# Relational graph layers, then edge-filtered messages summed per node and normalised

A Trainium2 kernel in raw Bass, and a series of changes to it. Each change is traced through the code, then its result is given.

The kernel runs three relational graph layers over 400000 edges and then an edge-filtered message layer whose results are summed per node. In `message_pass` the 625 groups of 640 edges are walked as 125 iterations of five slots: SP loads edge attributes and windows, TensorE transposes and multiplies, ScalarE copies PSUM results to SBUF and applies `ACT.Silu`, VectorE forms the messages, and GpSimd scatters them into `bucketed`. TensorE runs one slot ahead: `body` issues `hidden` and `spread_window` for a slot, then `turn` and `turn_onehot` for the next slot, then `filt`. Each engine has its own stream, so explicit semaphores such as `attr_turned`, `attr_t_ready`, `onehot_turned` and `onehot_t_ready` order every hand-over of a PSUM bank.

## The inputs

The reference program's inputs, by name, type and shape:

~~~text
x: float32 [12500, 64]
src: int32 [400000]
dst: int32 [400000]
edge_attr_64: float32 [400000, 64]
edge_type_16: int32 [400000]
L0_gnn_W: float32 [3, 16, 64, 64]
L0_gnn_W_root: float32 [3, 64, 64]
L0_gnn_bias: float32 [3, 64]
L1_gnn_Wf1: float32 [64, 64]
L1_gnn_bf1: float32 [64]
L1_gnn_Wf2: float32 [64, 64]
L1_gnn_bf2: float32 [64]
L1_gnn_Wl: float32 [64, 64]
L1_gnn_bl: float32 [64]
L1_gnn_gamma: float32 [64]
L1_gnn_beta: float32 [64]
~~~

## The kernel

This version passes the check below. Parts that the changes do not touch are left out, as marked.

~~~python
import concourse.bass as bass
from concourse import mybir
from contextlib import ExitStack
P = 128
N, D, R, E = 12500, 64, 16, 400000
LAYERS = 3
EPS = 1e-5
TILES = -(-N // P)
NP = TILES * P
FULL = N // P
REST = N - FULL * P
C = 5
GE = C * P
NG = E // GE
SLOTS = 5
ITERS = NG // SLOTS
GB = 125
NB = NG // GB
W = 64
ROUNDS = NP // W
BASE_MAX = NP - W
BK = -(-N // P)
NSG = NG + BK
SITER = 3
DM = D + 1
ZR = 64
ZB = GE // ZR
FAR = 100000.0
BANK = 512
# ... lines 30 to 32 left out
ALU = mybir.AluOpType
ACT = mybir.ActivationFunctionType
AX = mybir.AxisListType
def gnn_program(nc, x, src, dst, edge_attr, edge_type, w_rel, w_root, bias,
                wf1, bf1, wf2, bf2, wl, bl, gamma, beta, out):
    table = nc.dram_tensor("rel_table", (NP * R, D), F32, kind="Internal").ap()
    wxh = nc.dram_tensor("wxh_table", (NP, D), F32, kind="Internal").ap()
    dst_main = nc.dram_tensor("dst_main", (P, NG * C), F32, kind="Internal").ap()
    dst_missed = nc.dram_tensor("dst_missed", (P, NG * C), F32, kind="Internal").ap()
    base_main = nc.dram_tensor("base_main", (1, NG), I32, kind="Internal").ap()
    base_missed = nc.dram_tensor("base_missed", (1, NG), I32, kind="Internal").ap()
    dst_idx = nc.dram_tensor("dst_idx", (P, NG * C), I32, kind="Internal").ap()
    bucketed = nc.dram_tensor("bucketed", (NSG * GE, DM), F32, kind="Internal").ap()
    ctx = ExitStack()
    with ctx:
        def sb(name, shape, dt=F32):
            return ctx.enter_context(nc.sbuf_tensor(name, shape, dt))
        def sem(name):
            return ctx.enter_context(nc.semaphore(name))
# ... lines 52 to 71 left out
        part = sb("part", [P, 1])
        ident = sb("ident", [P, P])
        ones = sb("ones", [P, P])
        before = sb("before", [P, P])
# ... lines 76 to 119 left out
        ps = ctx.enter_context(nc.psum_tensor("ps", [P, 8 * BANK], F32))
        def bank(b, width=BANK):
            return ps[:, b * BANK:b * BANK + width]
        dve_step = sem("dve_step")
# ... lines 124 to 181 left out
                def _(pool):
                    pool.dma_reset(range(sem_nums[0], sem_nums[-1] + 1))
                    pool.sem_clear(range(sem_nums[0], sem_nums[-1] + 1))
# ... lines 185 to 197 left out
        with nc.Block() as block:
# ... lines 199 to 215 left out
            def _(pool):
                nc.gpsimd.iota(iota_i[:, :], pattern=[[1, P]], base=0, channel_multiplier=0).then_inc(iota_done, 1)
                nc.gpsimd.iota(part_i[:, :], pattern=[[0, 1]], base=0, channel_multiplier=1).then_inc(iota_done, 1)
            @block.vector
            def _(dve):
                nc.vector.memset(ones[:, :], 1.0)
                nc.vector.memset(feat[D:D + 1, :, :], 1.0)
                nc.vector.memset(hid_t[D:D + 1, :], 1.0)
                dve.wait_ge(iota_done, 2)
                nc.vector.tensor_copy(iota_b[:, :], iota_i[:, 0:W])
                nc.vector.tensor_copy(iota[:, :], iota_i[:, :])
                link(dve, nc.vector.tensor_copy(part[:, :], part_i[:, :]))
                nc.vector.tensor_scalar(ident[:, :], iota[:, :], part[:, 0:1], None, ALU.is_equal)
                nc.vector.tensor_scalar(before[:, :], iota[:, :], part[:, 0:1], None, ALU.is_gt)
                nc.vector.tensor_scalar(before_b[:, :], iota[:, :], part[:, 0:1], None, ALU.is_gt)
                nc.vector.memset(ones_b[:, :], 1.0)
        with nc.Block() as block:
            @block.vector
            def _(dve):
                nc.vector.tensor_copy(dst_rows, raw[:, 0].rearrange("q b e -> q (b e)"))
                nc.vector.tensor_scalar(base[:, :], base[:, :], float(BASE_MAX), None, ALU.min).then_inc(dve_step, 1)
                steps[0] += 1
                link(dve, nc.vector.tensor_scalar(idx_rows, raw[:, 1].rearrange("q b e -> q (b e)"),
                                                  float(R), None, ALU.mult))
                nc.vector.tensor_tensor(idx_rows, idx_rows, raw[:, 2].rearrange("q b e -> q (b e)"), ALU.add)
                nc.vector.tensor_copy(base_f[:, :], base[:, :])
                nc.vector.memset(base_b[:, :], -W)
        turned = sem("turned")
        untangled = sem("untangled")
        with nc.Block() as block:
            @block.tensor
            def _(pe):
                nc.tensor.matmul(bank(7), ones[0:1, :], base_f[:, 0:BANK], start=True, stop=True)
                nc.tensor.matmul(bank(6, NG - BANK), ones[0:1, :], base_f[:, BANK:NG], start=True, stop=True)
                for k, w in enumerate((wl_t, wf1_t, wf2_t)):
                    ins = nc.tensor.transpose(ps[0:D, 5 * BANK + k * D:5 * BANK + (k + 1) * D], wraw[:, k, :],
                                              ident[0:D, 0:D])
                ins.then_inc(turned, 1)
                n = 0
                for rows_f in (dst_rows, idx_rows):
                    v = rows_f.rearrange("q (b p c) -> q b p c", b=NB, c=C)
                    for b in range(NB):
                        for c in range(C):
                            if n >= 4:
                                pe.wait_ge(untangled, 1 + n - 3)
                            nc.tensor.transpose(bank(n % 4, GB), v[:, b, :, c], ident[0:GB, 0:GB]).then_inc(turned, 1)
                            n += 1
            @block.vector
            def _(dve):
# ... lines 265 to 269 left out
                for to in (norm, idx):
                    v = to[:, :].rearrange("p (b g c) -> p b g c", b=NB, c=C)
                    for b in range(NB):
                        for c in range(C):
                            dve.wait_ge(turned, n + 2)
                            nc.vector.tensor_copy(v[:, b, :, c], bank(n % 4, GB)).then_inc(untangled, 1)
                            n += 1
                dve.wait_ge(untangled, n + 1)
                dv = norm[:, :].rearrange("p (g c) -> p g c", c=C)
                lv = dstloc[:, :].rearrange("p (g c) -> p g c", c=C)
                nc.vector.tensor_tensor(lv[:, 0:BANK, :], dv[:, 0:BANK, :],
                                        bank(7).unsqueeze(2).to_broadcast([P, BANK, C]), ALU.subtract)
                link(dve, nc.vector.tensor_tensor(lv[:, BANK:NG, :], dv[:, BANK:NG, :],
                                                  bank(6, NG - BANK).unsqueeze(2).to_broadcast([P, NG - BANK, C]),
                                                  ALU.subtract))
                sc = wide[:, 0:NG * C]
# ... lines 286 to 299 left out
        with nc.Block() as block:
            @block.tensor
            def _(pe):
                nc.tensor.matmul(ps[0:1, 0:1], miss[:, :], ones[:, 0:1], start=True, stop=True).then_inc(missed, 1)
            @block.vector
            def _(dve):
                dve.wait_ge(missed, 1)
                nc.vector.tensor_copy(miss_i[:, :], ps[0:1, 0:1])
            @block.sync
            def _(sp):
                sp.dma_start(dst_main, dstloc[:, :]).then_inc(stored, 16)
                sp.dma_start(dst_missed, norm[:, :]).then_inc(stored, 16)
                sp.dma_start(base_main, base[:, :]).then_inc(stored, 16)
                sp.dma_start(dst_idx, wide[:, 2 * NG * C:3 * NG * C].bitcast(I32)).then_inc(stored, 16)
                sp.dma_start(base_missed, base_b[:, :]).then_inc(stored, 16)
                sp.wait_ge(stored, 80)
# ... lines 316 to 328 left out
        def count_pass():
            with nc.Block() as block:
                @block.vector
                def _(dve):
                    def operands(i, s):
                        make_onehot(i, s, True)
                        make_types(i, s, types_b).then_inc(types_ready, 1)
                    def body(i, last):
                        for s in range(SLOTS):
                            if s + 1 < SLOTS:
                                operands(i, s + 1)
                            elif not last:
                                operands(i + 1, 0)
                            n = i * SLOTS + s
                            at = cnt[:, bass.ds(window(dve, i, s), W)]
                            dve.wait_ge(sum_ready, n + 1)
                            dve.wait_ge(sum_taken, n + 2)
                            nc.vector.tensor_tensor(at, at, ps[0:R, s * BANK:s * BANK + W], ALU.add).then_inc(sum_taken, 1)
                    dve.sem_inc(sum_taken, 2)
                    operands(0, 0)
                    with dve.Fori(0, ITERS - 1) as i:
                        body(i, False)
                    body(ITERS - 1, True)
                    dve.wait_ge(sum_taken, NG + 2)
                @block.tensor
                def _(pe):
                    with pe.Fori(0, ITERS) as i:
                        for s in range(SLOTS):
                            pe.wait_ge(types_ready, i * SLOTS + s + 1)
                            for c in range(C):
                                ins = nc.tensor.matmul(ps[0:R, s * BANK:s * BANK + W], types_b[:, s, c, :],
                                                       onehot_b[:, s, c * W:(c + 1) * W],
                                                       start=(c == 0), stop=(c == C - 1))
                            ins.then_inc(sum_ready, 1)
            clear_pass_sems()
        zeros = x1[:, :, :].rearrange("p t d -> p (t d)")[:, 0:ZR * DM]
        blocks = bucketed.rearrange("(b r) f -> b (r f)", r=ZR)
        def gather_rows(block, frm, zero_first=False):
            @block.gpsimd
            def _(pool):
                if zero_first:
# ... lines 370 to 374 left out
                    pool.wait_ge(zeroed, 16 * ZB)
                with pool.Fori(0, ITERS) as i:
                    for s in range(SLOTS):
                        pool.wait_ge(idx_ready[s], i * 16 + 16)
# ... lines 379 to 402 left out
        def layer_pass(layer, first_round):
# ... lines 404 to 406 left out
            with nc.Block() as block:
                @block.sync
                def _(sp):
                    if rank:
                        for j in range(ZB):
                            sp.dma_start(blocks[(NG + 1) * ZB:(NSG - 1) * ZB, :].rearrange(
                                "(g j) x -> j g x", j=ZB)[j], zeros[0:BK - 2, :]).then_inc(static_zeroed, 16)
                        sp.dma_start(blocks[(NSG - 1) * ZB:NSG * ZB, :], zeros[0:ZB, :]).then_inc(static_zeroed, 16)
                    with sp.Fori(0, ITERS) as i:
                        for s in range(SLOTS):
                            feed_idx(sp, i, s)
                gather_rows(block, table, zero_first=rank)
                @block.scalar
                def _(act):
                    if first_layer:
                        with act.Fori(0, ITERS) as i:
                            for s in range(SLOTS):
                                act.wait_ge(types_turned, i * SLOTS + s + 1)
                                nc.scalar.copy(types_t[:, :, :].rearrange("r c p -> r (c p)"),
                                               ps[0:R, 2 * BANK:2 * BANK + GE]).then_inc(types_t_ready, 1)
                @block.vector
                def _(dve):
                    dve.sem_inc(sum_taken, SLOTS)
                    dve.sem_inc(filled_done, 1)
                    with dve.Fori(0, ITERS) as i:
                        for s in range(SLOTS):
                            n = i * SLOTS + s
# ... lines 434 to 436 left out
                            if count or rank:
                                make_buckets(dve, i, s)
                            make_onehot(i, s, False).then_inc(onehot_made, 1)
                            if first_layer:
                                dve.wait_ge(norms_ready, n + 1)
# ... lines 442 to 457 left out
                            if rank:
                                dve.wait_ge(filled_done, n + 1)
                                nc.vector.tensor_tensor(place[:, :, :], bank(6, C * BK).rearrange(
                                    "p (c b) -> p c b", c=C), filled[:, :].unsqueeze(1).to_broadcast([P, C, BK]),
                                    ALU.add).then_inc(place_step, 1)
# ... lines 463 to 470 left out
                            if count or rank:
                                dve.wait_ge(filled_done, n + 1)
                                nc.vector.tensor_tensor(filled[:, :], filled[:, :], bank(7, BK),
                                                        ALU.add).then_inc(filled_done, 1)
                            add_sum(dve, i, s, agg[:, bass.ds(window(dve, i, s), W)])
                    dve.wait_ge(sum_taken, NG + SLOTS)
                @block.tensor
                def _(pe):
                    with pe.Fori(0, ITERS) as i:
                        for s in range(SLOTS):
                            n = i * SLOTS + s
                            if count or rank:
                                pe.wait_ge(bucket_ready, n + 1)
                                pe.wait_ge(filled_done, n + 1)
                                if rank:
                                    nc.tensor.matmul(bank(6, C * BK), before_b[:, :], bucket_b[:, :, :].rearrange(
                                        "p c b -> p (c b)"), start=True, stop=False)
                                    for c in range(C - 1):
                                        nc.tensor.matmul(bank(6, C * BK)[:, (c + 1) * BK:C * BK].rearrange(
                                            "p (c b) -> p c b", b=BK), ones_b[:, :], bucket_b[:, c:c + 1, :].to_broadcast(
                                            [P, C - 1 - c, BK]), start=False, stop=(c == C - 2))
                                for c in range(C):
                                    ins = nc.tensor.matmul(bank(7, BK), ones_b[:, :], bucket_b[:, c, :],
                                                           start=(c == 0), stop=(c == C - 1))
                                ins.then_inc(bucket_sums, 1)
                            if first_layer:
                                pe.wait_ge(types_ready, n + 1)
                                for c in range(C):
                                    ins = nc.tensor.transpose(ps[0:R, 2 * BANK + c * P:2 * BANK + (c + 1) * P],
                                                              types[:, s, c, :], ident[:, :])
                                ins.then_inc(types_turned, 1)
                                at = cnt[:, bass.ds(window(pe, i, s), W)]
                                pe.wait_ge(types_t_ready, n + 1)
                                for c in range(C):
                                    ins = nc.tensor.matmul(ps[:, BANK + c * W:BANK + (c + 1) * W], types_t[:, c, :], at,
                                                           start=True, stop=True)
                                ins.then_inc(norms_ready, 1)
                            pe.wait_ge(weights_ready, n + 1)
# ... lines 509 to 515 left out
        def message_pass(windowed):
            with nc.Block() as block:
                @block.sync
                def _(sp):
                    av = edge_attr.rearrange("(g p c) d -> g p (c d)", p=P, c=C)
                    def body(i, first):
                        for s in range(SLOTS):
                            n = i * SLOTS + s
                            if windowed:
                                row = window(sp, i, s)
                            if not first:
                                sp.wait_ge(scattered[s], i * (16 * C))
                            sp.dma_start(attr[:, s, :, :].rearrange("p c d -> p (c d)"),
                                         av[bass.ds(n, 1), :, :].rearrange("o p f -> p (o f)")
                                         ).then_inc(attr_ready[s], 16)
                            if windowed:
                                sp.dma_start(window_in[:, s, :], wxh[bass.ds(row, W), :]).then_inc(window_ready[s], 16)
                            else:
                                sp.dma_start(idx_ring[:, s, :], dst_idx[:, chunk_cols(i, s)]).then_inc(idx_ready[s], 16)
                            sp.dma_start(slot_ring[:, s, :], etf[:, chunk_cols(i, s)].bitcast(I32)
                                         ).then_inc(slots_ready[s], 16)
                    body(0, True)
                    with sp.Fori(1, ITERS) as i:
                        body(i, False)
                    for s in range(SLOTS):
                        sp.wait_ge(scattered[s], ITERS * 16 * C)
                @block.gpsimd
                def _(pool):
                    def gather(i, s):
                        pool.wait_ge(idx_ready[s], i * 16 + 16)
                        nc.gpsimd.sem_inc(pool_go, 1)
                        for c in range(C):
                            nc.gpsimd.indirect_dma_start(
                                out=rows[:, s, c, :], out_offset=None, in_=wxh,
                                in_offset=bass.IndirectOffsetOnAxis(ap=idx_ring[:, s, c:c + 1], axis=0),
                            ).then_inc(gathered[s], 16)
                    with pool.Fori(0, ITERS) as i:
                        if not windowed:
                            for s in range(SLOTS):
                                gather(i, s)
                        for s in range(SLOTS):
                            pool.wait_ge(slots_ready[s], i * 16 + 16)
                            pool.wait_ge(msg_ready, i * SLOTS + s + 2)
                            nc.gpsimd.sem_inc(pool_go, 1)
                            for c in range(C):
                                nc.gpsimd.indirect_dma_start(
                                    out=bucketed, in_=msgs[:, s, c, :], in_offset=None,
                                    out_offset=bass.IndirectOffsetOnAxis(ap=slot_ring[:, s, c:c + 1], axis=0),
                                ).then_inc(scattered[s], 16)
                @block.tensor
                def _(pe):
                    def turn(i, s):
                        pe.wait_ge(attr_ready[s], i * 16 + 16)
                        nc.tensor.sem_inc(pe_go, 1)
                        for c in range(C):
                            ins = nc.tensor.transpose(ps[0:D, 2 * BANK + c * P:2 * BANK + (c + 1) * P],
                                                      attr[:, s, c, :], ident[:, :])
                        ins.then_inc(attr_turned, 1)
                    def turn_onehot(i, s):
                        if windowed:
                            pe.wait_ge(onehot_made, i * SLOTS + s + 1)
                            nc.tensor.sem_inc(pe_go, 1)
                            for c in range(C):
                                ins = nc.tensor.transpose(ps[0:W, 6 * BANK + c * P:6 * BANK + (c + 1) * P],
                                                          onehot[:, s, c, :], ident[:, :])
                            ins.then_inc(onehot_turned, 1)
                    def hidden(i, s):
                        pe.wait_ge(attr_t_ready, i * SLOTS + s + 1)
                        nc.tensor.sem_inc(pe_go, 1)
                        nc.tensor.matmul(ps[0:D, 4 * BANK:5 * BANK], wf1_t[:, :], attr_t[:, 0:BANK],
                                         start=True, stop=True)
                        nc.tensor.matmul(ps[0:D, 5 * BANK:4 * BANK + GE], wf1_t[:, :], attr_t[:, BANK:GE],
                                         start=True, stop=True).then_inc(hid_ready, 1)
                    def spread_window(i, s):
                        if windowed:
                            pe.wait_ge(onehot_t_ready, i * SLOTS + s + 1)
                            pe.wait_ge(window_ready[s], i * 16 + 16)
                            pe.wait_ge(wrows_ready, i * SLOTS + s + 1)
                            for c in range(C):
                                ins = nc.tensor.matmul(ps[:, c * D:(c + 1) * D], onehot_t[:, c * P:(c + 1) * P],
                                                       window_in[:, s, :], start=True, stop=True)
                            ins.then_inc(wrows_made, 1)
                    def filt(i, s):
                        pe.wait_ge(hid_t_ready, i * SLOTS + s + 1)
                        pe.wait_ge(msg_ready, i * SLOTS + s + 1)
                        for c in range(C):
                            ins = nc.tensor.matmul(ps[:, BANK + c * D:BANK + (c + 1) * D], hid_t[:, c * P:(c + 1) * P],
                                                   wf2_t[:, :], start=True, stop=True)
                        ins.then_inc(filt_ready, 1)
                    def body(i, last):
                        for s in range(SLOTS):
                            hidden(i, s)
                            spread_window(i, s)
                            if s + 1 < SLOTS:
                                turn(i, s + 1)
                                turn_onehot(i, s + 1)
                            elif not last:
                                turn(i + 1, 0)
                                turn_onehot(i + 1, 0)
                            filt(i, s)
                    turn(0, 0)
                    turn_onehot(0, 0)
                    with pe.Fori(0, ITERS - 1) as i:
                        body(i, False)
                    body(ITERS - 1, True)
                @block.scalar
                def _(act):
                    act.sem_inc(wrows_ready, 1)
                    with act.Fori(0, ITERS) as i:
                        for s in range(SLOTS):
                            n = i * SLOTS + s
                            act.wait_ge(attr_turned, n + 1)
                            nc.scalar.copy(attr_t[:, :], ps[0:D, 2 * BANK:2 * BANK + GE]).then_inc(attr_t_ready, 1)
                            if windowed:
                                act.wait_ge(onehot_turned, n + 1)
                                nc.scalar.copy(onehot_t[:, :], ps[0:W, 6 * BANK:6 * BANK + GE]
                                               ).then_inc(onehot_t_ready, 1)
                            act.wait_ge(hid_ready, n + 1)
                            nc.scalar.activation(hid_t[0:D, :], ps[0:D, 4 * BANK:4 * BANK + GE], ACT.Silu,
                                                 bias=bf1_sb[:, 0:1]).then_inc(hid_t_ready, 1)
                            if windowed:
                                act.wait_ge(wrows_made, n + 1)
                                nc.scalar.copy(rows[:, s].rearrange("p c d -> p (c d)"), ps[:, 0:C * D]
                                               ).then_inc(wrows_ready, 1)
                @block.vector
                def _(dve):
                    def window_onehot(i, s):
                        if windowed:
                            make_onehot(i, s, False).then_inc(onehot_made, 1)
                    def body(i, first, last):
                        for s in range(SLOTS):
                            n = i * SLOTS + s
                            if s + 1 < SLOTS:
                                window_onehot(i, s + 1)
                            elif not last:
                                window_onehot(i + 1, 0)
                            nc.vector.tensor_scalar(lo_i[:, s, :], idx[:, chunk_cols(i, s)], 4, P - 1,
                                                    ALU.logical_shift_right, ALU.bitwise_and).then_inc(lo_made, 1)
                            if not first:
                                dve.wait_ge(scattered[s], i * (16 * C))
                            dve.wait_ge(lo_made, n + 1)
                            nc.vector.tensor_copy(msgs[:, s, :, D], lo_i[:, s, :])
                            dve.wait_ge(filt_ready, n + 1)
                            if windowed:
                                dve.wait_ge(wrows_ready, n + 2)
                            else:
                                dve.wait_ge(gathered[s], i * (16 * C) + 16 * C)
                            nc.vector.tensor_tensor(msgs[:, s, :, 0:D], ps[:, BANK:BANK + C * D].rearrange(
                                "p (c d) -> p c d", c=C), rows[:, s], ALU.mult).then_inc(msg_ready, 1)
                    dve.sem_inc(msg_ready, 1)
                    window_onehot(0, 0)
                    body(0, True, False)
                    with dve.Fori(1, ITERS - 1) as i:
                        body(i, False, False)
                    body(ITERS - 1, False, True)
            clear_pass_sems()
        def bucket_plan():
# ... lines 673 to 688 left out
            with nc.Block() as block:
                @block.gpsimd
                def _(pool):
                    nc.gpsimd.iota(giota_i, pattern=[[1, NSG]], base=0, channel_multiplier=0).then_inc(iota_done, 1)
# ... lines 693 to 722 left out
                def _(pe):
                    pe.wait_ge(planned, 1)
                    nc.tensor.matmul(ps[0:BK, 0:1], whole, ones[:, 0:1], start=True, stop=True).then_inc(planned, 1)
                    pe.wait_ge(planned, 3)
                    nc.tensor.matmul(ps[:, BANK:BANK + BK], groups_w, before[0:BK, 0:BK], start=True, stop=True)
                    nc.tensor.matmul(ps[0:BK, 2 * BANK:2 * BANK + 1], before[0:BK, 0:BK], groups_c,
                                     start=True, stop=True).then_inc(planned, 1)
                    pe.wait_ge(planned, 5)
                    nc.tensor.matmul(ps[0:1, 3 * BANK:4 * BANK], ones[0:BK, 0:1], begun[:, 0:BANK], start=True, stop=True)
                    nc.tensor.matmul(ps[0:1, 4 * BANK:3 * BANK + NSG], ones[0:BK, 0:1], begun[:, BANK:NSG],
                                     start=True, stop=True).then_inc(planned, 1)
        def bucket_pass():
            with nc.Block() as block:
                @block.sync
                def _(sp):
                    bv = bucketed.rearrange("(g p c) f -> g p (c f)", p=P, c=C)
                    with sp.Fori(0, NSG // SITER) as i:
                        for s in range(SITER):
                            n = i * SITER + s
                            sp.wait_ge(sum_taken, n + 1)
                            sp.dma_start(sorted_in[:, s].rearrange("p c f -> p (c f)"),
                                         bv[bass.ds(n, 1), :, :].rearrange("o p f -> p (o f)")
                                         ).then_inc(sorted_ready[s], 16)
                @block.tensor
                def _(pe):
                    with pe.Fori(0, NSG // SITER) as i:
                        for s in range(SITER):
                            pe.wait_ge(onehot_made, i * SITER + s + 1)
                            for c in range(C):
                                ins = nc.tensor.matmul(ps[0:D, s * BANK:s * BANK + P], sorted_in[:, s, c, 0:D],
                                                       onehot_s[:, s, c, :], start=(c == 0), stop=(c == C - 1))
                            ins.then_inc(sum_ready, 1)
                @block.vector
                def _(dve):
                    def place_onehot(i, s):
                        dve.wait_ge(sorted_ready[s], i * 16 + 16)
                        nc.vector.tensor_tensor(onehot_s[:, s], iota[:, :].unsqueeze(1).to_broadcast([P, C, P]),
                                                sorted_in[:, s, :, D:DM].to_broadcast([P, C, P]),
                                                ALU.is_equal).then_inc(onehot_made, 1)
                    def body(i, last):
                        for s in range(SITER):
                            if s + 1 < SITER:
                                place_onehot(i, s + 1)
                            elif not last:
                                place_onehot(i + 1, 0)
                            n = i * SITER + s
                            node = dve.value_load(base_s[0:1, bass.ds(n, 1)], min_val=0, max_val=NP - P)
                            at = agg[:, bass.ds(node, P)]
                            dve.wait_ge(sum_ready, n + 1)
                            dve.wait_ge(sum_taken, n + SITER)
                            nc.vector.tensor_tensor(at, at, ps[0:D, s * BANK:s * BANK + P], ALU.add).then_inc(sum_taken, 1)
                    dve.sem_inc(sum_taken, SITER)
                    place_onehot(0, 0)
                    with dve.Fori(0, NSG // SITER - 1) as i:
                        body(i, False)
                    body(NSG // SITER - 1, True)
                    dve.wait_ge(sum_taken, NSG + SITER)
            clear_pass_sems()
# ... lines 781 to 784 left out
                def _(sp):
                    sp.dma_start(dstloc[:, :], dst_from).then_inc(round_sem, 16)
                    sp.dma_start(base[:, :], base_from).then_inc(round_sem, 16)
                    sp.wait_ge(round_sem, 32)
            with nc.Block() as block:
                @block.sync
                def _(sp):
                    sp.sem_clear(round_sem)
        def if_missed():
            return nc.values_load(miss_i[0:1, 0:1], engines=list(nc.engines), min_val=0, max_val=E) > 0
        def further_rounds(one_pass):
            with nc.If(if_missed()):
                nc.all_engine_barrier()
                load_windows(dst_missed, base_missed, 0)
                with nc.Fori(0, ROUNDS) as _k:
                    with nc.Block() as block:
                        @block.vector
                        def _(dve):
                            nc.vector.tensor_scalar(dstloc[:, :], dstloc[:, :], -float(W), None, ALU.add)
                            nc.vector.tensor_scalar(base[:, :], base[:, :], float(W), None, ALU.add)
# ... lines 805 to 809 left out
                def _(dve):
                    link(dve, nc.vector.tensor_reduce(mean[:, :], frm[:, :, :], axis=AX.X, op=ALU.add))
                    link(dve, nc.vector.tensor_scalar(mean[:, :], mean[:, :], 1.0 / D, None, ALU.mult))
                    link(dve, nc.vector.tensor_tensor(to[:, :, :], frm[:, :, :],
                                                      mean[:, :].unsqueeze(2).to_broadcast([P, TILES, D]), ALU.subtract))
                    link(dve, nc.vector.tensor_tensor(scratch, to[:, :, :], to[:, :, :], ALU.mult))
                    link(dve, nc.vector.tensor_reduce(var[:, :], scratch, axis=AX.X, op=ALU.add))
                    link(dve, nc.vector.tensor_scalar(var[:, :], var[:, :], 1.0 / D, EPS, ALU.mult, ALU.add))
            with nc.Block() as block:
                @block.scalar
                def _(act):
                    nc.scalar.activation(rstd[:, :], var[:, :], ACT.Sqrt)
            with nc.Block() as block:
                @block.vector
                def _(dve):
                    nc.vector.reciprocal(rstd[:, :], rstd[:, :])
        def build(layer, centred):
            rel = layer < LAYERS
            last = 2
            width = R * D if rel else D
            to_dram = table.rearrange("(n r) h -> n (r h)", r=R) if rel else wxh
# ... lines 831 to 833 left out
                    def _(sp):
                        load(sp, wrel_sb[:, :, :], w_rel[layer].rearrange("r i o -> i r o"))
                        sp.wait_ge(loaded, loads[0])
            with nc.Block() as block:
                @block.scalar
                def _(act):
                    act.sem_inc(evac_s, 2)
                    with act.Fori(0, TILES // 2) as i:
                        for k in range(2):
                            t = i * 2 + k
# ... lines 844 to 851 left out
                            if rel:
                                act.wait_ge(tile_prod, t + 1)
                                act.wait_ge(tile_stored[k], i * 16 + 16)
                                nc.scalar.copy(rel_out[:, k, BANK:2 * BANK],
                                               bank(2 * k + 1)).then_inc(evac_s, 1)
                @block.vector
                def _(dve):
                    dve.sem_inc(evac_v, 2)
                    if centred:
                        dve.sem_inc(tile_feat, 2)
                    with dve.Fori(0, TILES // 2) as i:
                        for k in range(2):
                            t = i * 2 + k
# ... lines 865 to 871 left out
                            nc.vector.tensor_copy(rel_out[:, k, 0:min(width, BANK)],
                                                  bank(2 * k, min(width, BANK)))
                            if rel:
                                start = ps[0:D, (4 + k) * BANK:(4 + k) * BANK + P]
# ... lines 876 to 880 left out
                def _(pe):
                    ahead = 2 if centred else 0
                    with pe.Fori(0, TILES // 2) as i:
                        for k in range(2):
                            t = i * 2 + k
                            if centred:
                                pe.wait_ge(tile_in, t + 1)
                                nc.tensor.sem_inc(pe_go, 1)
                                nc.tensor.transpose(ps[0:D, (6 + k) * BANK:(6 + k) * BANK + P], rows_in[:, k, :],
                                                    ident[:, :]).then_inc(tile_turned, 1)
                            pe.wait_ge(tile_feat, t + 1 + ahead)
                            pe.wait_ge(evac_v, t + 1)
                            if rel:
                                pe.wait_ge(evac_s, t + 1)
                                for b in range(2):
                                    nc.tensor.matmul(bank(2 * k + b), feat[0:D, k, :],
                                                     wrel_sb[:, :, :].rearrange("i r o -> i (r o)")[:, b * BANK:(b + 1) * BANK],
                                                     start=True, stop=True)
                                nc.tensor.matmul(ps[0:D, (4 + k) * BANK:(4 + k) * BANK + P], wroot_sb[:, layer, :],
                                                 feat[:, k, :], start=True, stop=True).then_inc(tile_prod, 1)
                            else:
                                nc.tensor.matmul(bank(2 * k, D), feat[:, k, :], wl_t[:, :],
                                                 start=True, stop=True).then_inc(tile_prod, 1)
                @block.sync
                def _(sp):
                    for k in range(2):
                        sp.sem_inc(tile_stored[k], 16)
                    with sp.Fori(0, TILES // 2) as i:
                        for k in range(2):
                            t = i * 2 + k
                            sp.wait_ge(evac_v, t + 3)
                            if rel:
                                sp.wait_ge(evac_s, t + 3)
                            sp.dma_start(to_dram[bass.ds(t * P, P), :], rel_out[:, k, 0:width]
                                         ).then_inc(tile_stored[k], 16)
                    for k in range(2):
                        sp.wait_ge(tile_stored[k], 16 + 16 * (TILES // 2))
            clear_pass_sems()
        def rows_of_agg(to, plus):
            with nc.Block() as block:
                @block.scalar
                def _(act):
                    with act.Fori(0, TILES // 2) as i:
                        for k in range(2):
                            t = i * 2 + k
                            act.wait_ge(evac_v, t + 1)
                            nc.scalar.copy(feat[0:D, k, :], agg[:, bass.ds(t * P, P)]).then_inc(tile_feat, 1)
                @block.tensor
                def _(pe):
                    with pe.Fori(0, TILES // 2) as i:
                        for k in range(2):
                            t = i * 2 + k
                            pe.wait_ge(tile_feat, t + 1)
                            nc.tensor.sem_inc(pe_go, 1)
                            nc.tensor.transpose(bank(k, D), feat[0:D, k, :], ident[0:D, 0:D]).then_inc(tile_turned, 1)
                @block.vector
                def _(dve):
                    dve.sem_inc(evac_v, 2)
                    with dve.Fori(0, TILES // 2) as i:
                        for k in range(2):
                            t = i * 2 + k
                            dst_ap = to[:, bass.ds(t, 1), :].rearrange("p o d -> p (o d)")
                            dve.wait_ge(tile_turned, t + 1)
                            if plus is None:
                                ins = nc.vector.tensor_copy(dst_ap, bank(k, D))
                            else:
                                ins = nc.vector.tensor_tensor(dst_ap, plus[:, bass.ds(t, 1), :].rearrange(
                                    "p o d -> p (o d)"), bank(k, D), ALU.add)
                            ins.then_inc(evac_v, 1)
            clear_pass_sems()
# ... lines 951 to 953 left out
                def _(dve):
                    link(dve, nc.vector.tensor_scalar(cnt, cnt, 1.0, None, ALU.max))
                    nc.vector.reciprocal(cnt, cnt)
        with nc.Block() as block:
            @block.vector
            def _(dve):
                nc.vector.memset(xn[:, FULL:TILES, :], 0.0).then_inc(missed, 1)
            @block.sync
            def _(sp):
                load(sp, xn[:, 0:FULL, :], x[0:FULL * P, :].rearrange("(t p) d -> p t d", p=P))
                sp.wait_ge(missed, 2)
                load(sp, xn[0:REST, FULL, :], x[FULL * P:N, :])
                sp.wait_ge(loaded, loads[0])
# ... lines 967 to 969 left out
            def _(dve):
                nc.vector.memset(cnt, 0.0)
                nc.vector.memset(filled[:, :], 0.0)
# ... lines 973 to 975 left out
        for layer in range(LAYERS):
            build(layer, x1 if layer == 0 else None)
            layer_pass(layer, True)
            further_rounds(lambda: layer_pass(layer, False))
            if layer == 1:
                bucket_plan()
        rows_of_agg(x1, xn)
        center(x1, xn)
        build(LAYERS, xn)
        message_pass(True)
        with nc.If(if_missed()):
            nc.all_engine_barrier()
            message_pass(False)
        bucket_pass()
        rows_of_agg(xn, None)
# ... lines 991 to 993 left out
            def _(dve):
                def spread(a):
                    return a.unsqueeze(1).to_broadcast([P, TILES, D])
                y = xn[:, :, :]
                link(dve, nc.vector.tensor_tensor(y, y, rstd[:, :].unsqueeze(2).to_broadcast([P, TILES, D]), ALU.mult))
                link(dve, nc.vector.tensor_tensor(y, y, spread(gamma_sb[:, :]), ALU.mult))
                link(dve, nc.vector.tensor_tensor(y, y, spread(beta_sb[:, :]), ALU.add))
                nc.vector.tensor_tensor(y, y, x1[:, :, :], ALU.add)
        with nc.Block() as block:
            @block.sync
            def _(sp):
                sp.dma_start(out[0:FULL * P, :].rearrange("(t p) d -> p t d", p=P),
                             xn[:, 0:FULL, :]).then_inc(stored, 16)
                sp.dma_start(out[FULL * P:N, :], xn[0:REST, FULL, :]).then_inc(stored, 16)
                sp.wait_ge(stored, 112)
_INS = ['x', 'src', 'dst', 'edge_attr_64', 'edge_type_16', 'L0_gnn_W', 'L0_gnn_W_root', 'L0_gnn_bias',
        'L1_gnn_Wf1', 'L1_gnn_bf1', 'L1_gnn_Wf2', 'L1_gnn_bf2', 'L1_gnn_Wl', 'L1_gnn_bl', 'L1_gnn_gamma', 'L1_gnn_beta']
_OUTS = [((N, D), 'float32')]
def kernel(**inputs):
# ... lines 1013 to 1015 left out
    from concourse.bass_utils import run_bass_kernel_spmd as _run
    nc = _bacc.Bacc("TRN2", target_bir_lowering=False, num_devices=1)
    arrays, args = {}, []
    for name in _INS:
        a = _np.ascontiguousarray(inputs[name])
        arrays[f"in_{name}_dram"] = a
        args.append(nc.dram_tensor(f"in_{name}_dram", a.shape, _mybir.dt.from_np(a.dtype), kind="ExternalInput").ap())
    for i, (shape, dtype) in enumerate(_OUTS):
        dt = _mybir.dt.from_np(_np.dtype(dtype))
        args.append(nc.dram_tensor(f"out_{i}_dram", shape, dt, kind="ExternalOutput").ap())
# ... lines 1026 to 1029 left out
~~~

## The check

Each version is built for the chip and then run in the instruction-level simulator with its race detector on. The run must end, and the outputs must be finite and agree with the reference within bounds. A version can fail by a data race (a PSUM bank conflict among them), a semaphore race, a deadlock, NaN or inf, wrong values, a read of memory that it has not written, or a refusal by the build. The simulator fills memory that was never written with NaN and refuses most reads of bytes that still belong to an earlier tile.

## Change 1, to the kernel above

~~~diff
--- before.py
+++ after.py
@@ -613,9 +613,13 @@
                                 turn(i + 1, 0)
                                 turn_onehot(i + 1, 0)
                             filt(i, s)
+                    def dense(n):
+                        for _ in range(n):
+                            nc.tensor.matmul(bank(7)[:, P:2 * P], ident[:, :], ident[:, :], start=True, stop=True)
                     turn(0, 0)
                     turn_onehot(0, 0)
                     with pe.Fori(0, ITERS - 1) as i:
+                        dense(12)
                         body(i, False)
                     body(ITERS - 1, True)
                 @block.scalar
~~~

The change defines `dense(n)`, which issues matmuls of `ident` into `bank(7)[:, P:2 * P]`, and calls `dense(12)` at the head of each PE loop iteration in `message_pass`. Two things are to be checked: whether no such matmul writes bank 7 while ScalarE copies `ps[0:W, 6 * BANK:6 * BANK + GE]` into `onehot_t`, and whether the transposes of `onehot` in bank 7 stay intact under `start=True`.

In `turn_onehot` the fifth transpose starts at column 6 * 512 + 4 * 128 = 3584, which is bank 7, columns 0 to 127, and its completion raises `onehot_turned`. ScalarE waits with `act.wait_ge(onehot_turned, n + 1)` and copies 640 columns, the last 128 of them from bank 7, partitions 0 to 63. At the first trip the PE stream is `turn(0, 0)`, `turn_onehot(0, 0)`, `dense(12)`. The next PE waits, for `attr_t_ready` in `hidden` and `onehot_t_ready` in `spread_window`, stand behind the twelve matmuls. Once `onehot_turned` is 1, the copy and the matmuls may therefore run together.

The matmuls write columns 128 to 255 on all 128 partitions. The PSUM page of the Trainium skill states that two engines on one bank and quadrant collide even at disjoint columns.

`start=True` clears written bits, not data, and no matmul of `dense` addresses columns 0 to 127, so the transposed values stay stored. ScalarE's read of them is what races with the PE writes in bank 7.

Verdict: it fails with a data race.

Result: the version failed with a data race.

~~~text
PsumBankConflict: PSUM bank conflict (core 0): Activation READ(ps) and the earlier PE WRITE(ps) both use PSUM bank 7, partitions 0-31, and nothing orders them: the earlier instruction is PE instruction #29479 and engine Activation is only synchronized with PE instructions through #29470. Two engines may not access one 2048-byte PSUM bank within the same 32-partition quadrant at the same time, reads included and whether or not their bytes overlap (here partitions 0-127 on PE and 0-63 on Activation): the bank is one single-ported RAM per partition and the hardware does not arbitrate. On trn2 the NEFF runs to completion and NRT reports TRAINIUM_NC_ERROR_TYPE_PSUM_COLLISION (NRT_EXEC_COMPLETED_WITH_ERR, code 1004), a colliding read can return corrupted data and a colliding Activation or DVE write is mostly dropped; measured for every pairing of a PE write, an Activation read or write and a DVE read or write in one block, clean across quadrants and across banks. Order the two with a semaphore wait, or put them on different banks. (neuron-cc's scheduler fences such pairs, in a pass concourse does not run; Tile serializes the accesses to each PSUM bank.)
[cut]
~~~

## Change 2, to the kernel above

This one passes the check and is taken as given; a later change starts from it.

~~~diff
--- before.py
+++ after.py
@@ -564,9 +564,11 @@
                                 ).then_inc(scattered[s], 16)
                 @block.tensor
                 def _(pe):
-                    def turn(i, s):
+                    def turn(i, s, dense=0):
                         pe.wait_ge(attr_ready[s], i * 16 + 16)
                         nc.tensor.sem_inc(pe_go, 1)
+                        for _ in range(dense):
+                            nc.tensor.matmul(bank(2, P), ident[:, :], ident[:, :], start=True, stop=True)
                         for c in range(C):
                             ins = nc.tensor.transpose(ps[0:D, 2 * BANK + c * P:2 * BANK + (c + 1) * P],
                                                       attr[:, s, c, :], ident[:, :])
@@ -602,7 +604,7 @@
                             ins = nc.tensor.matmul(ps[:, BANK + c * D:BANK + (c + 1) * D], hid_t[:, c * P:(c + 1) * P],
                                                    wf2_t[:, :], start=True, stop=True)
                         ins.then_inc(filt_ready, 1)
-                    def body(i, last):
+                    def body(i, last, dense=0):
                         for s in range(SLOTS):
                             hidden(i, s)
                             spread_window(i, s)
@@ -613,10 +615,13 @@
                                 turn(i + 1, 0)
                                 turn_onehot(i + 1, 0)
                             filt(i, s)
+                    def dense(n):
+                        for _ in range(n):
+                            nc.tensor.matmul(bank(7)[:, P:2 * P], ident[:, :], ident[:, :], start=True, stop=True)
                     turn(0, 0)
                     turn_onehot(0, 0)
                     with pe.Fori(0, ITERS - 1) as i:
-                        body(i, False)
+                        body(i, False, dense=16)
                     body(ITERS - 1, True)
                 @block.scalar
                 def _(act):
~~~

## Change 3, on top of change 2

~~~diff
--- before.py
+++ after.py
@@ -612,12 +612,9 @@
                                 turn(i, s + 1)
                                 turn_onehot(i, s + 1)
                             elif not last:
-                                turn(i + 1, 0)
+                                turn(i + 1, 0, dense)
                                 turn_onehot(i + 1, 0)
                             filt(i, s)
-                    def dense(n):
-                        for _ in range(n):
-                            nc.tensor.matmul(bank(7)[:, P:2 * P], ident[:, :], ident[:, :], start=True, stop=True)
                     turn(0, 0)
                     turn_onehot(0, 0)
                     with pe.Fori(0, ITERS - 1) as i:
~~~

The change passes `dense` from `body` to `turn`, so that looped iterations issue 16 matmuls before slot 0's transposes, and removes the function `dense(n)`. Two things are to be checked: whether ScalarE has finished copying the preceding slot into `attr_t` before those matmuls write `bank(2, P)`, and whether the transposes replace everything the matmuls leave in the part of bank 2 that is read.

In a looped `body(i, False, dense=16)`, slot 4 issues `hidden(i, 4)`, `spread_window(i, 4)` and then `turn(i + 1, 0, dense)`. `hidden(i, 4)` waits for `attr_t_ready` at i * 5 + 5, which ScalarE reaches when its copy for n = i * 5 + 4 completes. That is the preceding slot's read of banks 2 and 3, so it has ended before the 16 matmuls write `bank(2, P)`. ScalarE's following read of these banks waits for `attr_turned` at i * 5 + 6, raised by the last transpose of the same `turn`. The tensor engine page of the Trainium skill says matmuls complete in program order, so the 16 are finished by then.

The matmuls leave the identity in columns 0 to 127 of bank 2 on 128 partitions. The transpose with c = 0 writes `ps[0:D, 1024:1152]`, the same columns on partitions 0 to 63. Successive `turn` calls of the passing kernel already reuse those columns with no clearing matmul between, so a transpose overwrites. Partitions 64 to 127 keep the identity, but the copy reads `ps[0:D, 2 * BANK:2 * BANK + GE]` only.

Verdict: it passes the check.

Result: the version passed the check.

## Change 4, to the kernel above

This one passes the check and is taken as given; later changes start from it.

~~~diff
--- before.py
+++ after.py
@@ -564,9 +564,11 @@
                                 ).then_inc(scattered[s], 16)
                 @block.tensor
                 def _(pe):
-                    def turn(i, s):
+                    def turn(i, s, dense=0):
                         pe.wait_ge(attr_ready[s], i * 16 + 16)
                         nc.tensor.sem_inc(pe_go, 1)
+                        for _ in range(dense):
+                            nc.tensor.matmul(bank(2, P), ident[:, :], ident[:, :], start=True, stop=True)
                         for c in range(C):
                             ins = nc.tensor.transpose(ps[0:D, 2 * BANK + c * P:2 * BANK + (c + 1) * P],
                                                       attr[:, s, c, :], ident[:, :])
~~~

## Change 5, on top of change 4

~~~diff
--- before.py
+++ after.py
@@ -615,9 +615,14 @@
                                 turn(i + 1, 0)
                                 turn_onehot(i + 1, 0)
                             filt(i, s)
+                    def dense(n):
+                        for _ in range(n):
+                            nc.tensor.matmul(bank(7)[:, P:2 * P], ident[:, :], ident[:, :], start=True, stop=True)
                     turn(0, 0)
                     turn_onehot(0, 0)
-                    with pe.Fori(0, ITERS - 1) as i:
+                    body(0, False)
+                    dense(32)
+                    with pe.Fori(1, ITERS - 1) as i:
                         body(i, False)
                     body(ITERS - 1, True)
                 @block.scalar
~~~

The change defines `dense(n)`, peels iteration 0 from the PE loop, and calls `dense(32)` between `body(0, False)` and `Fori(1, ITERS - 1)`. Two things are to be checked: whether no matmul into `bank(7)[:, P:2 * P]` runs while ScalarE copies `ps[0:W, 6 * BANK:6 * BANK + GE]` into `onehot_t`, and whether the peeled call and the shortened loop cover each iteration exactly once.

`body(0, False)` ends slot 4 with `turn(1, 0)`, `turn_onehot(1, 0)` and `filt(0, 4)`, and `dense(32)` follows. `turn_onehot(1, 0)` raises `onehot_turned` to 6; its fifth transpose fills bank 7, columns 0 to 127. ScalarE, at n = 5, waits for 6 and copies 640 columns, the last 128 from bank 7. Between that transpose and the matmuls PE waits only in `filt(0, 4)`: `hid_t_ready` at 5 is the Silu of n = 4, and `msg_ready` at 5 is the initial increment plus the products of n = 0 to 3. Both precede the copy of n = 5. The PE wait for `onehot_t_ready` at 6 stands in `spread_window(1, 0)`, behind all 32 matmuls.

The iteration count is whole: 0, then 1 to 123 in 123 trips, then 124, which makes 125.

PE may thus write columns 128 to 255 of bank 7, on 128 partitions, while ScalarE reads partitions 0 to 63 of the same bank. By the Trainium skill's PSUM page, different columns of one bank and quadrant still collide, so this is a data race.

Verdict: it fails with a data race.

Result: the version failed with a data race.

~~~text
PsumBankConflict: PSUM bank conflict (core 0): Activation READ(ps) and the earlier PE WRITE(ps) both use PSUM bank 7, partitions 0-31, and nothing orders them: the earlier instruction is PE instruction #29585 and engine Activation is only synchronized with PE instructions through #29575. Two engines may not access one 2048-byte PSUM bank within the same 32-partition quadrant at the same time, reads included and whether or not their bytes overlap (here partitions 0-127 on PE and 0-63 on Activation): the bank is one single-ported RAM per partition and the hardware does not arbitrate. On trn2 the NEFF runs to completion and NRT reports TRAINIUM_NC_ERROR_TYPE_PSUM_COLLISION (NRT_EXEC_COMPLETED_WITH_ERR, code 1004), a colliding read can return corrupted data and a colliding Activation or DVE write is mostly dropped; measured for every pairing of a PE write, an Activation read or write and a DVE read or write in one block, clean across quadrants and across banks. Order the two with a semaphore wait, or put them on different banks. (neuron-cc's scheduler fences such pairs, in a pass concourse does not run; Tile serializes the accesses to each PSUM bank.)
[cut]
~~~
